# A change to a kernel

A Trainium2 kernel in raw Bass. Each change is traced through the code before it is run; then its result is given, and at the end why.

## The inputs

The reference program's inputs, by name, type and shape:

~~~text
x: float32 [4, 256, 256]
fside_BxSxS_0: float32 [4, 256, 256]
cond_512: float32 [4, 64]
L0_cond_w: float32 [256]
L0_cond_u: float32 [256]
L0_attn_Wq: float32 [2048, 256]
L0_attn_bq: float32 [2048]
L0_attn_Wk: float32 [512, 256]
L0_attn_bk: float32 [512]
L0_attn_Wv: float32 [512, 256]
L0_attn_bv: float32 [512]
L0_attn_Wo: float32 [256, 2048]
L0_attn_bo: float32 [256]
L0_attn_key_weights: float32 [32]
L0_cond2_w: float32 [256]
L0_cond2_u: float32 [256]
L0_ffn_gate_w: float32 [8, 256]
L0_ffn_w_gate: float32 [8, 256, 176]
L0_ffn_w_up: float32 [8, 256, 176]
L0_ffn_w_down: float32 [8, 176, 256]
L0_ffn_shgate_w: float32 [256]
L0_ffn_shw_gate: float32 [256, 352]
L0_ffn_shw_up: float32 [256, 352]
L0_ffn_shw_down: float32 [352, 256]
L1_cond_w: float32 [256]
L1_cond_u: float32 [256]
L1_attn_w1: float32 [320, 256]
L1_attn_b1: float32 [320]
L1_attn_conv_w: float32 [320, 320, 4]
L1_attn_conv_b: float32 [320]
L1_attn_wa: float32 [320, 320]
L1_attn_ba: float32 [320]
L1_attn_wx: float32 [320, 320]
L1_attn_bx: float32 [320]
L1_attn_lam: float32 [320]
L1_attn_w2: float32 [256, 320]
L1_attn_b2: float32 [256]
L1_cond2_w: float32 [256]
L1_cond2_u: float32 [256]
L1_ffn_wg: float32 [256, 8]
L1_ffn_fc1_w: float32 [8, 256, 1024]
L1_ffn_fc1_b: float32 [8, 1024]
L1_ffn_fc2_w: float32 [8, 1024, 256]
L1_ffn_fc2_b: float32 [8, 256]
L2_cond_w: float32 [256]
L2_cond_u: float32 [256]
L2_attn_Wq: float32 [256, 2048]
L2_attn_Wk: float32 [256, 2048]
L2_attn_Wv: float32 [256, 2048]
L2_attn_Wo: float32 [2048, 256]
L2_attn_bo: float32 [256]
L2_cond2_w: float32 [256]
L2_cond2_u: float32 [256]
L2_ffn_weight: float32 [256, 256]
L2_ffn_scale_weight: float32 [256]
L2_ffn_bias: float32 [256]
L3_cond_w: float32 [256]
L3_cond_u: float32 [256]
L3_attn_time_decay: float32 [256]
L3_attn_time_first: float32 [256]
L3_attn_time_mix_k: float32 [1, 1, 256]
L3_attn_time_mix_v: float32 [1, 1, 256]
L3_attn_time_mix_r: float32 [1, 1, 256]
L3_attn_Wk: float32 [256, 256]
L3_attn_Wv: float32 [256, 256]
L3_attn_Wr: float32 [256, 256]
L3_attn_Wo: float32 [256, 256]
L3_cond2_w: float32 [256]
L3_cond2_u: float32 [256]
L3_ffn_gate_w: float32 [8, 256]
L3_ffn_w_gate: float32 [8, 256, 176]
L3_ffn_w_up: float32 [8, 256, 176]
L3_ffn_w_down: float32 [8, 176, 256]
L3_ffn_sw_gate: float32 [256, 704]
L3_ffn_sw_up: float32 [256, 704]
L3_ffn_sw_down: float32 [704, 256]
L3_ffn_shared_gate_w: float32 [256, 1]
~~~

## The kernel

This version passes the check below. Parts that the changes do not touch are left out, as marked.

~~~python
from contextlib import ExitStack
import numpy as np
import concourse.bass as bass
from concourse import mybir
P = 128
NB, T, C = 4, 256, 256
NT = NB * T
CH = C // P
HALF = NT // 2
NL = 8
NP = CH * NB
TOGETHER = ((0,), (1,), (2,), (3,), (4,), (5, 6, 7))
# ... lines 13 to 41 left out
        self.eng, self.sem, self.base, self.n = eng, sem, 0, 0
# ... lines 43 to 47 left out
    def link(self, ins):
        self.mark(ins)
        self.wait()
    def enter(self, i, per):
        self.kept = self.base + self.n
        self.base, self.n, self.per = self.kept + i * per, 0, per
    def leave(self, count):
        assert self.n == self.per, (self.n, self.per)
        self.base, self.n = self.kept + count * self.per, 0
def build_program(nc, io, stages=8):
    outer = ExitStack()
    def sem(name):
        return outer.enter_context(nc.semaphore(name))
    def keep(name, shape, dt=F32):
        return outer.enter_context(nc.sbuf_tensor(name, shape, dt))
    xT = keep("xT", [P, CH, NT])
    xin = keep("xin", [P, CH, NT])
    fside = keep("fside", [P, CH, NT])
# ... lines 66 to 69 left out
    mod = keep("mod", [P, 3, CH, NT])
# ... lines 71 to 74 left out
    scan_inputs = ExitStack()
    ek, ekv, ek_back, ekv_back = (scan_inputs.enter_context(nc.sbuf_tensor(n, [P, CH, NT], F32))
# ... lines 77 to 85 left out
    exp_ready = sem("exp_ready")
    steps = {"dve": Steps(nc.vector, dve_steps_sem), "act": Steps(nc.scalar, act_steps_sem),
             "pool": Steps(nc.gpsimd, pool_steps_sem)}
    dstep, astep, pstep = steps["dve"], steps["act"], steps["pool"]
# ... lines 90 to 110 left out
    def piece_pool(pool, l, i, k):
        pool.wait_ge(euk_ready, turn_of(l, i) + 1)
        pool.wait_ge(scans_ready, turn_of(l, i) + 1)
        pstep.mark(pool.tensor_tensor(sums[:, k, :, :], scans[:, k, :, 0, :], scans[:, k, :, 1, :], ALU.add))
        pstep.link(pool.tensor_tensor(terms[:, k, 0, :], terms[:, k, 1, :], part(fside, i), ALU.mult))
        pool.tensor_tensor(sums[:, k, :, :], sums[:, k, :, :], terms[:, k, :, :], ALU.add).then_inc(sums_ready, 1)
    PIECE_POOL_STEPS = 2
    def piece_finish(dve, l, i, k):
        dve.wait_ge(sums_ready, turn_of(l, i) + 1)
        den = sums[:, k, 1, :]
        dstep.link(dve.tensor_scalar(den, den, 1e-8, None, ALU.max))
        dstep.link(dve.reciprocal(den, den))
        dstep.mark(dve.tensor_tensor(part(mod[:, l % 3], i), sums[:, k, 0, :], den, ALU.mult))
# ... lines 124 to 136 left out
    def condition_act(act, sig):
        for h in range(2):
            half = slice(h * HALF, (h + 1) * HALF)
            act.activation(sig[:, :, half], xT[:, :, half], ACT.Sigmoid).then_inc(sig_ready, 1)
    def condition_dve(dve, l, sig):
        dstep.wait()
        for b in range(NB):
            if b % 2 == 0:
                dve.wait_ge(sig_ready, 2 * l + b // 2 + 1)
            c = slice(b * T, (b + 1) * T)
            ins = dve.scalar_tensor_tensor(out=xin[:, :, c], in0=sig[:, :, c], scalar=gain[:, b:b + 1],
                                           in1=mod[:, l % 3, :, c], op0=ALU.mult, op1=ALU.mult)
        ins.then_inc(xin_ready, 1)
    tok_dram = nc.dram_tensor("token_scratch", (NT, C), F32, kind="Internal").ap()
    eo_dram = nc.dram_tensor("expert_out_scratch", (SLOTS, C), F32, kind="Internal").ap()
    def stage_first():
        with ExitStack() as st:
# ... lines 154 to 156 left out
            fmin = st.enter_context(nc.sbuf_tensor("fmin", [P, CH, NT], F32))
            s_vec, s_x, s_f, s_c, s_id = sem("ld_vecs"), sem("ld_x"), sem("ld_f"), sem("ld_cond"), sem("ld_ident")
            s_tfsum, s_tf, s_fmin, s_ek, s_wexp = (sem(n) for n in ("tf_sum", "tf", "f_min", "ek_rdy", "w_exp"))
# ... lines 160 to 171 left out
            def _(pool):
                pstep.link(pool.memset(scans[:, :, :, :, :], 0.0))
# ... lines 174 to 210 left out
    def stage_l0_attn(l):
        NU = L0_GROUP * NB
        NPROJ = 4 + 2 * L0_GROUP
        with ExitStack() as st:
            def sb(name, shape, dt=F32):
                return st.enter_context(nc.sbuf_tensor(name, shape, dt))
            sig = sb("sigA", [P, CH, NT])
# ... lines 218 to 224 left out
            kraw, kswap = sb("kraw", [P, NT]), sb("kswap", [P, NT])
            qraw, qswap = sb("qraw", [P, NT]), sb("qswap", [P, NT])
            t1, t2 = sb("t1", [P, NT]), sb("t2", [P, NT])
            kz = sb("kz", [P, NB, 2, T])
            vtok = sb("vtok", [P, 2 * NB, P])
            qr = sb("qr", [P, 2, NT])
# ... lines 231 to 233 left out
            oT = sb("oT", [P, L0_GROUP, NT])
# ... lines 235 to 240 left out
            names = ("w_kvq w_wo ld_rope proj_done proj_evac s_ready max_ready exp_done recip_ready norm_done "
                     "pt_ready pt_dve pt_act o_ready o_evac wo_done wo_added rope_done t1_ready swap_k swap_q "
                     "cols_ready colv_ready zeroed").split()
# ... lines 244 to 260 left out
            def _(sp):
# ... lines 262 to 268 left out
                def swap(n, j):
                    src, dst, done = (kraw, kswap, "swap_k") if j == 0 else (qraw, qswap, "swap_q")
                    sp.wait_ge(s["proj_evac"], NPROJ * n + (2 if j == 0 else group(j - 1) + 2))
                    for q in range(4):
                        sp.dma_start(dst[32 * q:32 * q + 32, :], src[32 * (q ^ 1):32 * (q ^ 1) + 32, :]) \
                            .then_inc(s[done], 16)
# ... lines 275 to 292 left out
            def _(pool):
# ... lines 294 to 298 left out
                def pair(c, more):
                    for u in range(NU):
# ... lines 301 to 305 left out
                        pstep.mark(pool.tensor_tensor(p1, p1, rs[:, 0:2].unsqueeze(2).to_broadcast([P, 2, T]), ALU.mult))
# ... lines 307 to 317 left out
                with pool.Fori(0, LAST) as c:
                    pstep.enter(c, 2 * PIECE_POOL_STEPS + NU)
                    pair(c, True)
                pstep.leave(LAST)
                pair(LAST, False)
            @block.scalar
            def _(act):
                def evac(n, g, out, **k):
                    act.wait_ge(s["proj_done"], NPROJ * n + g + 1)
                    act.activation(out, proj_bank(g)[:, :], ACT.Identity, **k).then_inc(s["proj_evac"], 1)
                def evac_k(n, h):
# ... lines 329 to 331 left out
                    evac(n, h, kraw[:, h * HALF:(h + 1) * HALF], bias=cols[:, 0:1])
                def evac_q(n, m, h):
                    if h == 0:
                        act.wait_ge(s["rope_done"], 5 * n + (1 if m == 0 else m + 2))
                    evac(n, group(m) + h, qraw[:, h * HALF:(h + 1) * HALF], scale=cols[:, 1 + m:2 + m],
                         bias=cols[:, 5 + m:6 + m])
                def evac_v(n, h):
                    evac(n, 4 + h, vtok[:, NB * h:NB * h + NB, :].rearrange("p a f -> p (a f)"))
# ... lines 340 to 386 left out
                condition_act(act, sig)
# ... lines 388 to 397 left out
            def _(dve):
# ... lines 399 to 407 left out
                def rope_sum(n, j):
                    swapped, done, count = (kswap, "swap_k", n + 1) if j == 0 else (qswap, "swap_q", 4 * n + j)
                    dve.wait_ge(s["rope_done"], 5 * n + j + 1)
                    dve.wait_ge(s[done], 64 * count)
                    dstep.link(dve.tensor_tensor(heads(t2[:, :], NB), heads(swapped[:, :], NB), sinb, ALU.mult))
                    dve.wait_ge(s["t1_ready"], 5 * n + j + 1)
                    if j == 0:
                        need(dve, s["s_ready"], NU * n)
                        for r in range(2):
                            h = slice(64 * r, 64 * r + 64)
# ... lines 418 to 470 left out
                condition_dve(dve, l, sig)
# ... lines 472 to 592 left out
    def route_act(act, lt, n):
        act.wait_ge(sub_ready, n)
        act.activation(lt[:, 1, :, :], lt[:, 1, :, :], ACT.Exp).then_inc(exp_ready, 1)
    def route_dve(dve, lt, one, rank, n):
# ... lines 597 to 599 left out
        dve.wait_ge(exp_ready, n)
# ... lines 601 to 612 left out
    moe_names = ("ld_gate router_done shared_ready comb_ready rows_done rows_ready gu_done silu_done prod_ready "
                 "hid_ready down_done gu0 gu1 dn0 dn1 x_hi x_lo gu_hi gu_lo dn_hi dn_lo").split()
    moe_sems = {n: sem("moe_" + n) for n in moe_names}
    moe_left = {n: 0 for n in moe_names}
    def stage_moe(l, name):
# ... lines 618 to 620 left out
        with ExitStack() as st:
            def sb(n, shape, dt=F32):
                return st.enter_context(nc.sbuf_tensor(name + n, shape, dt))
            sig = sb("sig", [P, CH, NT])
# ... lines 625 to 628 left out
            xin_hi, xin_lo = sb("xin_hi", [P, CH, NT], F32R), sb("xin_lo", [P, CH, NT], F32R)
# ... lines 630 to 634 left out
            wide = sig[:, :, :].rearrange("p c (t r) -> p c t r", t=8)
            rowsb = sig
            act_g = sb("actg", [P, 2, HALF])
            hid = sb("hid", [P, NCH, NT])
# ... lines 639 to 680 left out
            def next_split(split, ch, q):
                if q % 2 == 0 and not (isinstance(ch, int) and ch == NCH - 1):
                    split(ch + 1, (q // 2 + 1) % 2)
# ... lines 684 to 696 left out
            def _(pool):
                def weigh(ch, which):
                    after(pool, "prod_ready", 2 * ch + 2)
# ... lines 700 to 709 left out
                with pool.Fori(1, half) as i:
                    pstep.enter(i - 1, PIECE_POOL_STEPS if more else 0)
# ... lines 712 to 714 left out
                pstep.leave(half - 1)
# ... lines 716 to 722 left out
            def _(act):
# ... lines 724 to 727 left out
                def dn_split(ch, k, n):
# ... lines 729 to 734 left out
                    for h in range(2):
                        half = slice(h * HALF, (h + 1) * HALF)
                        act.activation(hid_hi[:, k, half], hid_of(ch)[:, half], ACT.Identity).then_inc(s["dn_hi"], 1)
                condition_act(act, sig)
# ... lines 739 to 747 left out
                def silu(ch, h, i, q):
                    next_split(gu_split, ch, q)
                    after(act, "gu_done", 2 * ch + h + 1)
                    after(act, "prod_ready", 2 * ch + h - 1)
# ... lines 752 to 762 left out
            def _(dve):
# ... lines 764 to 766 left out
                def dn_split(ch, k, n):
                    for h in range(2):
                        half = slice(h * HALF, (h + 1) * HALF)
# ... lines 770 to 774 left out
                condition_dve(dve, l, sig)
# ... lines 776 to 795 left out
                def multiply(ch, h, i, q):
                    next_split(gu_split, ch, q)
                    after(dve, "silu_done", 2 * ch + h + 1)
                    dve.tensor_tensor(hid[:, ds(ch, 1), h * HALF:(h + 1) * HALF].rearrange("p a t -> p (a t)"),
                                      act_g[:, h, :], ps_u[:, h, :], ALU.mult).then_inc(s["prod_ready"], 1)
# ... lines 801 to 811 left out
            def _(pe):
# ... lines 813 to 819 left out
                def gate_up(ch, k, n):
                    after(pe, "gu_lo", ch + 1)
                    for h in range(2):
                        after(pe, "prod_ready", 2 * ch + h - 1)
# ... lines 824 to 853 left out
            left.update(ld_gate=32, gu_done=2 * NCH, silu_done=2 * NCH, prod_ready=2 * NCH, hid_ready=NCH, down_done=NCH)
# ... lines 855 to 859 left out
    def stage_l1_attn(l):
# ... lines 861 to 863 left out
        with ExitStack() as st:
            def sb(n, shape, dt=F32):
                return st.enter_context(nc.sbuf_tensor("R_" + n, shape, dt))
            sig = sb("sig", [P, CH, NT])
# ... lines 868 to 873 left out
            conv = sb("conv", [P, RC, NT])
            rec = sb("rec", [P, RC, NT])
            inp = sb("inp", [P, RC, NT])
            mul = sb("mul", [P, RC, NT])
            lam = sb("lam", [P, 6, RC])
            ps = st.enter_context(nc.psum_tensor("R_ps", [P, 8, HALF], F32))
            names = ("ld_w1 ld_conv ld_gate ld_w2 zeroed done evac lam_ln "
                     "lam_ready a2_ready one_minus root_ready ix_ready scan_ready out_read").split()
# ... lines 882 to 884 left out
            h512 = lambda h: slice(h * HALF, (h + 1) * HALF)
# ... lines 886 to 893 left out
            def _(pool):
                pool.memset(hid[:, :, :, :], 0.0)
                pstep.link(pool.memset(hid2[:, :, :], 0.0))
                pstep.link(pool.memset(conv[64:P, 2, :], 0.0))
                pool.memset(inp[64:P, 2, :], 0.0).then_inc(s["zeroed"], 1)
                block_pool(pool, l + 1)
                for h in range(2):
                    pool.wait_ge(s["evac"], G_GATE + 6 * (h + 1))
                    for f in range(RC):
                        n = rows[f]
                        ins = pool.tensor_tensor(inp[0:n, f, h512(h)], inp[0:n, f, h512(h)], conv[0:n, f, h512(h)], ALU.mult)
                        if f == RC - 2:
                            pstep.link(ins)
# ... lines 907 to 909 left out
            def _(act):
                condition_act(act, sig)
# ... lines 912 to 916 left out
                for h in range(2):
                    for f in range(RC):
                        g = 3 * h + f
                        act.wait_ge(s["done"], g + 1)
# ... lines 921 to 927 left out
                        ins.then_inc(s["evac"], 1)
                for h in range(2):
                    for f in range(RC):
# ... lines 931 to 933 left out
                        act.wait_ge(s["done"], g + 1)
                        act.activation(conv[0:n, f, h512(h)], ps[0:n, g % 8, :], ACT.Identity,
                                       bias=vec("convb", f)[0:n, :]).then_inc(s["evac"], 1)
                for h in range(2):
                    for f in range(RC):
                        for j, (dst, b) in enumerate(((rec, "ba"), (inp, "bx"))):
                            g, n = G_GATE + 6 * h + 2 * f + j, rows[f]
                            act.wait_ge(s["done"], g + 1)
                            act.activation(dst[0:n, f, h512(h)], ps[0:n, g % 8, :], ACT.Sigmoid,
                                           bias=vec(b, f)[0:n, :]).then_inc(s["evac"], 1)
                act.wait_ge(s["lam_ready"], 1)
                act.wait_ge(s["evac"], G_OUT)
# ... lines 946 to 961 left out
            def _(dve):
                lv = vecs[:, VEC["lam"][0]:VEC["lam"][0] + RC]
                condition_dve(dve, l, sig)
# ... lines 965 to 976 left out
                for h in range(2):
# ... lines 978 to 982 left out
                    for f in range(RC):
                        n = rows[f]
                        for b in (2 * h, 2 * h + 1):
                            c = slice(b * T, (b + 1) * T)
                            ins = dve.tensor_tensor_scan(inp[0:n, f, c], rec[0:n, f, c], mul[0:n, f, c], 0.0, ALU.mult, ALU.add)
                    ins.then_inc(s["scan_ready"], 1)
                for h in range(2):
                    for m in range(CH):
                        dve.wait_ge(s["done"], G_OUT + 2 * h + m + 1)
# ... lines 992 to 995 left out
            def _(pe):
                group = [0]
                def product(pairs, n):
                    g = group[0]
                    group[0] += 1
                    if g >= 8:
                        pe.wait_ge(s["evac"], g - 7)
                    for i, (w, x) in enumerate(pairs):
                        ins = pe.matmul(ps[0:n, g % 8, :], w, x, start=(i == 0), stop=(i == len(pairs) - 1))
                    ins.then_inc(s["done"], 1)
# ... lines 1006 to 1011 left out
                for h in range(2):
                    pe.wait_ge(s["evac"], 3 * (h + 1))
                    b = slice(2 * h, 2 * h + 2)
                    for f in range(RC):
                        c = slice(f * P, f * P + rows[f])
# ... lines 1017 to 1019 left out
                for h in range(2):
                    pe.wait_ge(s["evac"], G_CONV + 3 * (h + 1))
                    for f in range(RC):
                        c = slice(f * P, f * P + rows[f])
# ... lines 1024 to 1030 left out
    def stage_l1_ffn(l):
        HC = FF // P
        with ExitStack() as st:
            def sb(n, shape, dt=F32):
                return st.enter_context(nc.sbuf_tensor("E_" + n, shape, dt))
            tok = sb("tok", [P, 8, C])
            sig = tok[:, :, :].rearrange("p a b -> p (a b)").rearrange("p (c t) -> p c t", c=CH)
# ... lines 1038 to 1045 left out
            before = sb("before", [P, NE * 16])
# ... lines 1047 to 1062 left out
            names = ("ld_gate ld_fc2b fc1_0 fc1_1 fc2_0 fc2_1 router_done x_turned tok_ready tok_stored "
                     "before_ready count_done same_ready token_done token_ready slot_ready rows0 rows1 rows2 rows3 "
                     "rows_turned dT_act dT_dve fc1_done gelu_done fc2_done eo_ready eo_st0 eo_st1 bias_ready "
                     "y_ready y_turned").split()
# ... lines 1067 to 1100 left out
            def _(pool):
                pool.wait_ge(s["tok_stored"], 16)
                pool.wait_ge(s["token_ready"], 1)
                for i in range(16):
                    pool.indirect_dma_start(out=rows[:, i, :], out_offset=None, in_=tok_dram,
                                            in_offset=bass.IndirectOffsetOnAxis(ap=tokeni[:, i:i + 1], axis=0),
                                            bounds_check=NT - 1, oob_is_err=False).then_inc(s[f"rows{i // 4}"], 16)
                with pool.Fori(0, NE // 2) as j:
                    pstep.enter(j, 2 * PIECE_POOL_STEPS)
                    for k in range(2):
                        piece_pool(pool, l + 1, 2 * j + k, k)
                pstep.leave(NE // 2)
# ... lines 1113 to 1121 left out
            def _(act):
                act.sem_inc(s["gelu_done"], HC // 2)
                condition_act(act, sig)
# ... lines 1125 to 1157 left out
            def _(dve):
                dve.sem_inc(s["eo_ready"], 2)
                condition_dve(dve, l, sig)
# ... lines 1161 to 1309 left out
    def stage_l2_attn(l):
# ... lines 1311 to 1313 left out
        with ExitStack() as st:
            def sb(n, shape, dt=F32):
                return st.enter_context(nc.sbuf_tensor("K_" + n, shape, dt))
            sig = sb("sig", [P, CH, NT])
# ... lines 1318 to 1326 left out
            xin_hi, xin_lo = sb("xin_hi", [P, CH, NT], F32R), sb("xin_lo", [P, CH, NT], F32R)
# ... lines 1328 to 1335 left out
            names = ("wqkv0 wqkv1 wo0 wo1 zeroed q_done q_evac kvp_done kvp_evac kv_done kv_evac o_done quot_ready "
                     "t_done t_evac t_low y_done y_added x_hi x_lo w_hi w_lo wo_hi wo_lo").split()
# ... lines 1338 to 1355 left out
            def next_split(split, j, i):
                if j % 2 == 0 and not (isinstance(i, int) and 2 * i + j // 2 == PAIRS - 1):
                    split(2 * i + j // 2 + 1, 1 - j // 2, i + j // 2)
# ... lines 1359 to 1371 left out
            def _(pool):
                pstep.mark(pool.memset(kv[:, :, :, :], 0.0))
                pool.memset(vs[:, :, :, :, HD:HS], 1.0).then_inc(s["zeroed"], 1)
                def split(p, k, n):
                    pool.wait_ge(s["w_hi"], p + 1)
                    pool.tensor_tensor(wqkv_lo[:, k, :, :], wqkv[:, k, :, :], wqkv_hi[:, k, :, :],
                                       ALU.subtract).then_inc(s["w_lo"], 1)
# ... lines 1379 to 1381 left out
                def parts(i):
                    for j in range(0, PER, 2):
                        next_split(split, j, i)
# ... lines 1385 to 1387 left out
                split(0, 0, 0)
                with pool.Fori(0, ITER - 1) as i:
                    pstep.enter(i, 3 * PIECE_POOL_STEPS)
                    parts(i)
                pstep.leave(ITER - 1)
                parts(ITER - 1)
            @block.scalar
            def _(act):
                def split(p, k, n):
                    act.wait_ge(s[f"wqkv{k}"], 16 * n + 16)
                    need(act, s["kvp_done"], 4 * (p - 1))
                    act.activation(wqkv_hi[:, k, :, :], wqkv[:, k, :, :], ACT.Identity).then_inc(s["w_hi"], 1)
# ... lines 1400 to 1403 left out
                condition_act(act, sig)
                split(0, 0, 0)
# ... lines 1406 to 1409 left out
                def step(n, j, i):
# ... lines 1411 to 1424 left out
                    next_split(split, j, i)
# ... lines 1426 to 1434 left out
            def _(dve):
# ... lines 1436 to 1438 left out
                condition_dve(dve, l, sig)
# ... lines 1440 to 1450 left out
                def step(n, j, i):
                    dve.wait_ge(s["kv_done"], n + 1)
                    need(dve, s["o_done"], n - 1)
                    for r in range(2):
                        h = slice(HD * r, HD * r + HD)
# ... lines 1456 to 1531 left out
                def step(n, j, i):
                    first = isinstance(n, int)
                    if j % 2 == 0:
                        pe.wait_ge(s["w_lo"], 2 * i + j // 2 + 1)
                    if first and n < 2:
                        pe.wait_ge(s["x_lo"], n + 1)
                    queries(n, j)
                    if not (first and n < 1):
                        weighted(n - 1, (j + 3) % 4)
                    keys_values(n, j, 0)
                    if not (first and n < 2):
                        k = (j + 2) % 4
                        if k % 2 == 0:
                            pe.wait_ge(s["wo_lo"], 2 * i + 1 if j >= 2 else 2 * i)
                        pe.wait_ge(s["t_low"], n - 1)
                        output(n - 2, k, 0)
                    keys_values(n, j, 1)
                    if not (first and n < 1):
                        turn(n - 1)
                    if not (first and n < 2):
                        output(n - 2, (j + 2) % 4, 1)
                    key_value(n, j)
                loop(pe, step)
                weighted(STEPS - 1, 3)
                pe.wait_ge(s["wo_lo"], PAIRS)
                pe.wait_ge(s["t_low"], STEPS - 1)
                for ch in range(CH):
                    output(STEPS - 2, 2, ch)
                turn(STEPS - 1)
                pe.wait_ge(s["t_low"], STEPS)
                for ch in range(CH):
                    output(STEPS - 1, 3, ch)
    def stage_l2_ffn(l):
        with ExitStack() as st:
            sig = st.enter_context(nc.sbuf_tensor("F_sig", [P, CH, NT], F32))
            w = st.enter_context(nc.sbuf_tensor("F_w", [P, CH, C], F32))
            scaled = st.enter_context(nc.sbuf_tensor("F_scaled", [P, 4, HALF], F32))
            ps = st.enter_context(nc.psum_tensor("F_ps", [P, 4, HALF], F32))
            s = {n: sem("F_" + n) for n in ("ld_w", "done", "scaled")}
            block = st.enter_context(nc.Block())
            half = lambda h: slice(h * HALF, (h + 1) * HALF)
            @block.sync
            def _(sp):
                sp.dma_start(w[:, :, :], io["l2_w"]).then_inc(s["ld_w"], 16)
            @block.scalar
            def _(act):
                condition_act(act, sig)
                for g in range(4):
                    act.wait_ge(s["done"], g + 1)
                    act.activation(scaled[:, g, :], ps[:, g, :], ACT.Identity, scale=vec("fscale", g % 2),
                                   bias=vec("fbias", g % 2)).then_inc(s["scaled"], 1)
            @block.vector
            def _(dve):
                condition_dve(dve, l, sig)
                for g in range(4):
                    dve.wait_ge(s["scaled"], g + 1)
                    x = xT[:, g % 2, half(g // 2)]
                    dstep.mark(dve.tensor_tensor(x, x, scaled[:, g, :], ALU.add))
            @block.tensor
            def _(pe):
                pe.wait_ge(s["ld_w"], 16)
                pe.wait_ge(xin_ready, l + 1)
                for g in range(4):
                    m = g % 2
                    for k in range(CH):
                        ins = pe.matmul(ps[:, g, :], w[:, k, m * P:(m + 1) * P], xin[:, k, half(g // 2)],
                                        start=(k == 0), stop=(k == CH - 1))
                    ins.then_inc(s["done"], 1)
    def stage_l3_attn(l):
        LOW = -1.0e38
        with ExitStack() as st:
            def sb(n, shape, dt=F32):
                return st.enter_context(nc.sbuf_tensor("V_" + n, shape, dt))
            sig = sb("sig", [P, CH, NT])
            w = sb("w", [P, 4, CH, C])
            mixed = sb("mixed", [P, 3, CH, NT])
            rest = sb("rest", [P, 8])
            k, v, r = sb("k", [P, CH, NT]), sb("v", [P, CH, NT]), sb("r", [P, CH, NT])
            top = sb("top", [P, CH, NB, T + 1])
            num = sb("num", [P, CH, NB, T + 1])
# ... lines 1612 to 1624 stand in the diff
            @block.gpsimd
            def _(pool):
                for ch in range(CH):
                    pool.wait_ge(s["exp_ready"], 2 * ch + 1)
# ... lines 1629 to 1634 stand in the diff
                act.activation(rest[:, 6:8], vecs[:, VEC["decay"][0]:VEC["decay"][0] + 2], ACT.Exp).then_inc(s["w_exp"], 1)
                act.wait_ge(xin_ready, l + 1)
# ... lines 1637 to 1653 stand in the diff
                dve.memset(top[:, :, :, 0:1], LOW)
                dve.memset(num[:, :, :, 0:1], 0.0)
                dve.memset(den[:, :, :, 0:1], 0.0)
                dstep.link(dve.tensor_scalar(rest[:, 0:6], vecs[:, VEC["mk"][0]:VEC["mk"][0] + 6], -1.0, 1.0, ALU.mult, ALU.add))
                for j in range(3):
                    for ch in range(CH):
                        dve.wait_ge(s["scaled"], 2 * j + ch + 1)
                        m = wave(mixed[:, j, ch, :])[:, :, 1:T]
                        ins = dve.scalar_tensor_tensor(out=m, in0=wave(xin[:, ch, :])[:, :, 0:T - 1],
                                                       scalar=rest[:, 2 * j + ch:2 * j + ch + 1], in1=m, op0=ALU.mult, op1=ALU.add)
# ... lines 1664 to 1670 stand in the diff
                    for b in range(NB):
                        ins = dve.tensor_tensor_scan(top[:, ch, b, 1:T + 1], decayed.to_broadcast([P, T]),
                                                     k[:, ch, b * T:(b + 1) * T], LOW, ALU.add, ALU.max)
                    dstep.link(ins)
                    before, after = top[:, ch, :, 0:T], top[:, ch, :, 1:T + 1]
                    dve.scalar_tensor_tensor(out=wave(keep1[:, ch, :]), in0=before, scalar=decayed, in1=after,
                                             op0=ALU.add, op1=ALU.subtract)
                    dve.tensor_tensor(wave(keep2[:, ch, :]), kc, after, ALU.subtract).then_inc(s["diff_ready"], 1)
                    dstep.link(dve.scalar_tensor_tensor(out=wave(out2[:, ch, :]), in0=kc, scalar=first, in1=before,
                                                        op0=ALU.add, op1=ALU.max))
                    dstep.link(dve.tensor_tensor(wave(out1[:, ch, :]), before, wave(out2[:, ch, :]), ALU.subtract))
                    dve.scalar_tensor_tensor(out=wave(out2[:, ch, :]), in0=kc, scalar=first, in1=wave(out2[:, ch, :]),
                                             op0=ALU.add, op1=ALU.subtract).then_inc(s["diff_ready"], 1)
                for ch in range(CH):
                    dve.wait_ge(s["exp_ready"], 2 * ch + 1)
# ... lines 1686 to 1706 stand in the diff
                    x = xT[:, g // 2, half(g % 2)]
                    dstep.mark(dve.tensor_tensor(x, x, ps[:, (12 + g) % 8, :], ALU.add))
            @block.tensor
            def _(pe):
                pe.wait_ge(s["ld_w"], 16)
                for g in range(16):
                    j, m, h = g // 4, g // 2 % 2, g % 2
                    if j < 3:
                        pe.wait_ge(s["mixed"], j + 1)
                    elif g == 12:
                        pe.wait_ge(s["rwkv_ready"], 2)
                    if g >= 8:
                        pe.wait_ge(s["evac"], g - 7)
                    for c in range(CH):
                        src = mixed[:, j, c, half(h)] if j < 3 else r[:, c, half(h)]
                        ins = pe.matmul(ps[:, g % 8, :], w[:, j, c, m * P:(m + 1) * P], src, start=(c == 0), stop=(c == CH - 1))
                    ins.then_inc(s["done"], 1)
    def stage_last():
        with ExitStack() as st:
            stored = sem("stored")
            block = st.enter_context(nc.Block())
            @block.sync
            def _(sp):
                sp.dma_start(io["yT"], xT[:, :, :]).then_inc(stored, 16)
                sp.wait_ge(stored, 16)
    if stages >= 1:
        stage_l0_attn(0)
    if stages >= 2:
        stage_moe(1, "L0")
    if stages >= 3:
        stage_l1_attn(2)
    if stages >= 4:
# ... lines 1739 to 1749 stand in the diff
    outer.close()
def chunks(a, axis, n):
    pad = [(0, 0)] * a.ndim
    pad[axis] = (0, n * P - a.shape[axis])
    a = np.pad(a, pad)
    return a.reshape(a.shape[:axis] + (n, P) + a.shape[axis + 1:])
def features(a):
    n = -(-a.shape[0] // P)
    return chunks(a, 0, n).transpose(1, 0, 2)
def columns(v, n):
    return chunks(v.reshape(-1), 0, n).T
def lay_out(i):
    f = np.float32
    out = {}
    tokens = lambda a: a.reshape(NT, C).T.reshape(CH, P, NT).transpose(1, 0, 2)
    out["xT"], out["fT"] = tokens(i["x"]), tokens(i["fside_BxSxS_0"])
    out["cond"] = np.broadcast_to(i["cond_512"], (P, NB, 64))
    out["ident"] = np.eye(P, dtype=f)
    conds = ["L0_cond", "L0_cond2", "L1_cond", "L1_cond2", "L2_cond", "L2_cond2", "L3_cond", "L3_cond2"]
    pieces = {
        "w": np.concatenate([columns(i[c + "_w"], CH) for c in conds], 1),
        "u": np.repeat(np.concatenate([columns(i[c + "_u"], CH) for c in conds], 1), NB, axis=1),
        "bq": i["L0_attn_bq"].reshape(4, 2, 4, HD).transpose(1, 3, 0, 2).reshape(P, 16),
        "kw": np.repeat(i["L0_attn_key_weights"].reshape(4, 2, 4).transpose(1, 0, 2), HD, axis=0).reshape(P, 16),
        "bk": columns(i["L0_attn_bk"], 4), "bv": columns(i["L0_attn_bv"], 4), "bo0": columns(i["L0_attn_bo"], 2),
        "b1": columns(np.concatenate([i["L1_attn_b1"], i["L1_attn_b1"][2 * P:]]), 3), "convb": columns(i["L1_attn_conv_b"], 3),
        "ba": columns(i["L1_attn_ba"], 3), "bx": columns(i["L1_attn_bx"], 3), "lam": columns(i["L1_attn_lam"], 3),
        "b2": columns(i["L1_attn_b2"], 2), "fc1b": columns(i["L1_ffn_fc1_b"], NE * FF // P),
        "bo2": columns(i["L2_attn_bo"], 2), "fscale": columns(i["L2_ffn_scale_weight"], 2),
        "fbias": columns(i["L2_ffn_bias"], 2), "decay": columns(i["L3_attn_time_decay"], 2),
        "first": columns(i["L3_attn_time_first"], 2), "mk": columns(i["L3_attn_time_mix_k"], 2),
        "mv": columns(i["L3_attn_time_mix_v"], 2), "mr": columns(i["L3_attn_time_mix_r"], 2),
    }
    out["vecs"] = np.concatenate([pieces[n] for n in VEC], 1)
    inv = (f(1.0) / f(10000.0) ** (np.arange(0, HD, 2, dtype=f) / f(HD))).astype(f)
    ang = np.arange(T, dtype=f)[None, :] * inv[:, None]
    cos, sin = np.cos(ang), np.sin(ang)
    out["rope"] = np.stack([np.concatenate([cos] * 4), np.concatenate([-sin, sin] * 2)], 1).astype(f)
    out["mask"] = np.where(np.arange(T)[None, :] - P > np.arange(P)[:, None], f(NEG), f(0))
    wq = i["L0_attn_Wq"].reshape(4, 2, 4, HD, CH, P).transpose(0, 5, 2, 4, 1, 3).reshape(4, P, 1024)
    wk = i["L0_attn_Wk"].reshape(4, P, CH, P).transpose(0, 3, 2, 1).reshape(4, P, 256)
    wv = i["L0_attn_Wv"].reshape(4, P, CH, P).transpose(0, 3, 2, 1).reshape(4, P, 256)
    wo = i["L0_attn_Wo"].reshape(C, 4, 2, 4, HD).transpose(1, 2, 4, 3, 0).reshape(4, P, 1024)
    out["w_l0a"] = np.concatenate([wk, wv, wq, wo], 2)
    for name, sh in (("L0", ("shw_gate", "shw_up", "shw_down")), ("L3", ("sw_gate", "sw_up", "sw_down"))):
        g = lambda n: i[f"{name}_ffn_{n}"]
        shared = g("shgate_w" if name == "L0" else "shared_gate_w").reshape(C, 1)
        out[name + "_gate"] = features(np.concatenate([g("gate_w").T, shared], 1))
        n = -(-g(sh[0]).shape[1] // P)
        up = []
        for a, b in (("w_gate", sh[0]), ("w_up", sh[1])):
            experts = g(a).reshape(NE, C, EH * NE // P, P // NE).transpose(1, 2, 0, 3).reshape(C, -1, P)
            m = np.concatenate([experts, chunks(g(b), 1, n)], 1)
            up.append(m.reshape(CH, P, -1, P).transpose(2, 1, 0, 3).reshape(-1, P, 2 * P))
        experts = g("w_down").reshape(NE, EH * NE // P, P // NE, C).transpose(1, 0, 2, 3).reshape(-1, P, C)
        down = np.concatenate([experts, chunks(g(sh[2]), 0, n)], 0)
        out[name + "_w"] = np.concatenate(up + [down], 2)
    out["rank"] = np.broadcast_to(np.arange(NE, 0, -1, dtype=f), (P, 8, NE))
    w1 = i["L1_attn_w1"].T
    out["l1_w1"] = features(np.concatenate([w1, w1[:, 2 * P:]], 1))
    cw = i["L1_attn_conv_w"].transpose(2, 1, 0)
    full = cw[:, :2 * P].reshape(TAPS * CH, P, R1)
    half = cw[:, 2 * P:].reshape(2, P, R1)
    out["l1_conv"] = np.concatenate([full, half], 0).transpose(1, 0, 2)
    out["l1_gate"] = np.stack([features(i["L1_attn_wa"].T), features(i["L1_attn_wx"].T)], 1)
    out["l1_w2"] = features(i["L1_attn_w2"].T)
    out["l1_wg"] = features(i["L1_ffn_wg"])
    n16, later = 2 * NT // P, np.arange(P)[:, None] > np.arange(P)[None, :]
    carry = np.broadcast_to(np.arange(n16) > 0, (NE, n16)).reshape(-1)
    slots = np.broadcast_to(np.arange(NE) * CAP, (n16, NE)).reshape(-1)
    out["seq"] = np.stack([np.where(later, f(-1), f(0)), np.ones((P, P), f), np.broadcast_to(carry, (P, P)),
                           np.broadcast_to(slots, (P, P))], 1).astype(f)
    tokens_of = np.arange(P)[:, None] + P * (np.arange(n16) % (NT // P))[None, :]
    out["ids"] = np.concatenate([np.broadcast_to(np.arange(CAP), (P, CAP)), tokens_of], 1).astype(f)
    out["l1_fc1"] = i["L1_ffn_fc1_w"].reshape(NE, CH, P, FF).transpose(0, 2, 1, 3).reshape(NE, P, CH * FF)
    out["l1_fc2"] = i["L1_ffn_fc2_w"].reshape(NE, FF // P, P, C).transpose(0, 2, 1, 3).reshape(NE, P, FF // P * C)
    out["l1_fc2b"] = i["L1_ffn_fc2_b"].reshape(1, NE * C)
    w = np.stack([i["L2_attn_" + n].reshape(CH, P, L2_PAIRS, P) for n in ("Wq", "Wk", "Wv")], 3)
    out["l2_wqkv"] = w.transpose(2, 1, 0, 3, 4).reshape(L2_PAIRS, P, CH * 3 * P)
    out["l2_wo"] = i["L2_attn_Wo"].reshape(L2_PAIRS, P, C)
# ... lines 1830 to 1832 left out
def kernel(**inputs):
# ... lines 1834 to 1839 left out
    io["yT"] = nc.dram_tensor("yT_dram", (P, CH, NT), F32, kind="ExternalOutput").ap()
# ... lines 1841 to 1843 left out
    return y.transpose(1, 0, 2).reshape(C, NT).T.reshape(NB, T, C)
~~~

## The check

Each version is built for the chip and then run in the instruction-level simulator with its race detector on. The run must end, and the outputs must be finite and agree with the reference within bounds. A version can fail by a data race, a semaphore race, a deadlock, NaN or inf, wrong values, a read of memory that it has not written, or a refusal by the build. The simulator fills memory that was never written with NaN and refuses most reads of bytes that still belong to an earlier tile. The race detector takes semaphore waits and drains, with what follows from them, as order. Queue order serves between TensorE's matmuls and transposes, except in the row-tile case below; on another engine it does not order a compute instruction's write after an earlier compute instruction's read, whatever the distance. It also counts as data races, when nothing orders them, two engines on one PSUM bank and 32-partition quadrant, reads included; two matmuls from different row tiles of one tiling mode into one bank and quadrant; and two Pool instructions in which different Q7 cores both read or both write the same 16 partitions, the cores being counted from each operand's start partition. A wait on an engine's compute instruction covers its earlier compute instructions. Most reads of SBUF or PSUM bytes last written under another tensor's name are refused, padding included.

## Change 1, to the kernel above

~~~diff
--- before.py
+++ after.py
@@ -1612,13 +1612,13 @@
             den = sb("den", [P, CH, NB, T + 1])
             grow = sb("grow", [P, CH, NT])
             ps = st.enter_context(nc.psum_tensor("V_ps", [P, 8, HALF], F32))
-            names = "ld_w w_exp scaled mixed done evac diff_ready exp_ready prod_ready rwkv_ready".split()
+            keep1, keep2 = sb("keep1", [P, CH, NT]), sb("keep2", [P, CH, NT])
+            out1, out2 = sb("out1", [P, CH, NT]), sig
+            names = "ld_w w_exp scaled mixed done evac diff_ready exp_ready prod_ready num_ready top_ready rwkv_ready".split()
             s = {n: sem("V_" + n) for n in names}
             block = st.enter_context(nc.Block())
             half = lambda h: slice(h * HALF, (h + 1) * HALF)
             wave = lambda x: x.rearrange("p (b t) -> p b t", b=NB)
-            keep1, keep2 = mixed[:, 0], mixed[:, 1]
-            out1, out2 = mixed[:, 2], sig
             @block.sync
             def _(sp):
                 sp.dma_start(w[:, :, :, :], io["l3_w"]).then_inc(s["ld_w"], 16)
@@ -1629,6 +1629,14 @@
                     pool.tensor_tensor(grow[:, ch, :], keep2[:, ch, :], v[:, ch, :], ALU.mult).then_inc(s["prod_ready"], 1)
                     pool.wait_ge(s["exp_ready"], 2 * ch + 2)
                     pool.tensor_tensor(k[:, ch, :], out2[:, ch, :], v[:, ch, :], ALU.mult).then_inc(s["prod_ready"], 1)
+                pool.wait_ge(s["prod_ready"], 2 * CH)
+                pool.wait_ge(s["evac"], 12)
+                for ch in range(CH):
+                    pool.wait_ge(s["num_ready"], ch + 1)
+                    n = num[:, ch, :, 0:T]
+                    pstep.link(pool.tensor_tensor(n, n, wave(out1[:, ch, :]), ALU.mult))
+                    pstep.link(pool.tensor_tensor(n, n, wave(k[:, ch, :]), ALU.add))
+                    pool.tensor_tensor(wave(r[:, ch, :]), wave(r[:, ch, :]), n, ALU.mult).then_inc(s["top_ready"], 1)
             @block.scalar
             def _(act):
                 condition_act(act, sig)
@@ -1637,17 +1645,21 @@
                 for j, n in enumerate(("mk", "mv", "mr")):
                     for ch in range(CH):
                         act.activation(mixed[:, j, ch, :], xin[:, ch, :], ACT.Identity, scale=vec(n, ch)).then_inc(s["scaled"], 1)
-                for g in range(12):
+                def evac(g):
                     dst, ch, h = (k, v, r)[g // 4], g // 2 % 2, g % 2
                     act.wait_ge(s["done"], g + 1)
                     act.activation(dst[:, ch, half(h)], ps[:, g % 8, :], ACT.Sigmoid if g >= 8 else ACT.Identity) \
                         .then_inc(s["evac"], 1)
+                for g in range(8):
+                    evac(g)
                 for ch in range(CH):
                     for j, pair in enumerate(((keep1, keep2), (out1, out2))):
                         act.wait_ge(s["diff_ready"], 2 * ch + j + 1)
                         for x in pair:
                             ins = act.activation(x[:, ch, :], x[:, ch, :], ACT.Exp)
                         ins.then_inc(s["exp_ready"], 1)
+                for g in range(8, 12):
+                    evac(g)
             @block.vector
             def _(dve):
                 condition_dve(dve, l, sig)
@@ -1664,7 +1676,6 @@
                     ins.then_inc(s["mixed"], 1)
                 dve.wait_ge(s["w_exp"], 1)
                 dstep.link(dve.tensor_scalar(rest[:, 6:8], rest[:, 6:8], -1.0, None, ALU.mult))
-                dve.wait_ge(s["done"], 12)
                 dve.wait_ge(s["evac"], 4)
                 for ch in range(CH):
                     decayed, first, kc = rest[:, 6 + ch:7 + ch], vec("first", ch), wave(k[:, ch, :])
@@ -1686,21 +1697,21 @@
                     dve.wait_ge(s["prod_ready"], 2 * ch + 1)
                     for b in range(NB):
                         c = slice(b * T, (b + 1) * T)
-                        dve.tensor_tensor_scan(num[:, ch, b, 1:T + 1], keep1[:, ch, c], grow[:, ch, c], 0.0, ALU.mult, ALU.add)
+                        ins = dve.tensor_tensor_scan(num[:, ch, b, 1:T + 1], keep1[:, ch, c], grow[:, ch, c], 0.0,
+                                                     ALU.mult, ALU.add)
+                    ins.then_inc(s["num_ready"], 1)
+                    for b in range(NB):
+                        c = slice(b * T, (b + 1) * T)
                         ins = dve.tensor_tensor_scan(den[:, ch, b, 1:T + 1], keep1[:, ch, c], keep2[:, ch, c], 0.0,
                                                      ALU.mult, ALU.add)
                     dstep.link(ins)
                     dve.wait_ge(s["exp_ready"], 2 * ch + 2)
-                    n, d = num[:, ch, :, 0:T], den[:, ch, :, 0:T]
-                    e1, e2 = wave(out1[:, ch, :]), wave(out2[:, ch, :])
-                    dve.tensor_tensor(n, n, e1, ALU.mult)
+                    d, e1, e2 = den[:, ch, :, 0:T], wave(out1[:, ch, :]), wave(out2[:, ch, :])
                     dstep.link(dve.tensor_tensor(d, d, e1, ALU.mult))
                     dve.wait_ge(s["prod_ready"], 2 * ch + 2)
-                    dve.tensor_tensor(n, n, wave(k[:, ch, :]), ALU.add)
                     dstep.link(dve.tensor_tensor(e2, d, e2, ALU.add))
                     dstep.link(dve.reciprocal(e2, e2))
-                    dve.wait_ge(s["evac"], 12)
-                    dstep.link(dve.tensor_tensor(e2, n, e2, ALU.mult))
+                    dve.wait_ge(s["top_ready"], ch + 1)
                     dve.tensor_tensor(r[:, ch, :], r[:, ch, :], out2[:, ch, :], ALU.mult).then_inc(s["rwkv_ready"], 1)
                 for g in range(4):
                     dve.wait_ge(s["done"], 12 + g + 1)
@@ -1739,11 +1750,11 @@
         stage_l1_ffn(3)
     if stages >= 5:
         stage_l2_attn(4)
+    scan_inputs.close()
     if stages >= 6:
         stage_l2_ffn(5)
     if stages >= 7:
         stage_l3_attn(6)
-    scan_inputs.close()
     if stages >= 8:
         stage_moe(7, "L3")
     stage_last()
~~~

### Trace

1. The diff, hunk by hunk.
   - Hunk 1: `keep1`, `keep2` and `out1` become own SBUF tensors of [P, CH, NT] instead of views of `mixed`. `out2` stays `sig`. Semaphores `num_ready` and `top_ready` are added.
   - Hunk 2: Pool gains a second loop that updates `num` and multiplies it into `r`.
   - Hunk 3: ACT evacuates groups 0 to 7, then does the exponentials, then groups 8 to 11.
   - Hunk 4: DVE loses `wait_ge(s["done"], 12)`.
   - Hunk 5: DVE scans `num` first and increments `num_ready`. It drops its numerator work and the wait on evac 12, and waits on `top_ready` before the product with `out2`.
   - Hunk 6: `scan_inputs.close()` moves to before `stage_l2_ffn`.

2. Hunk 1, first writers. One [P, 2, 1024] fp32 tensor is 8192 bytes per partition, so the three add 24576. For each ch DVE writes `wave(keep1[:, ch, :])`, `wave(keep2[:, ch, :])` and `wave(out1[:, ch, :])`, each 4 x 256 = 1024 columns. Both ch are done before any reader passes `diff_ready` for that ch. Every byte is written under its own name before ACT reads it.

3. Hunk 1, `sig` as `out2`. Can DVE overwrite `sig` while `condition_dve` still reads it? The last instruction there increments `xin_ready`. ACT waits on `xin_ready` at l + 1 before the activations that raise `scaled`, and DVE waits on `scaled` up to 6. That chain reaches back to the last read of `sig`.

4. Space. The stage gains 24 KiB, and the four scan inputs give back 4 x 8 = 32 KiB before it is allocated, so live bytes in `stage_l3_attn` fall by 8 KiB. The allocator's treatment of that hole is not printed. The old code closed the same stack between stages too.

5. Hunk 6, late users of `ek` and its companions. Does any layer still scan after `stage_l2_attn`? `TOGETHER` ends in `(5, 6, 7)`, and the L2 Pool loop has `pstep.enter(i, 3 * PIECE_POOL_STEPS)`, three pieces per iteration. `stage_l2_ffn` has no Pool block and no piece call. All of `stage_l3_attn` is visible with the diff and calls none either. `condition_dve` reads only `mod`. The last scan therefore precedes the new close. The tensors that may take the bytes, such as `F_sig` and `F_w`, are written by ACT or DMA before they are read.

6. Hunk 2, Pool's new loop with CH = 2. At entry `wait_ge(prod_ready, 4)` holds after its own four products, numbered grow0, k0, grow1, k1, so `k` is complete. The first loop also waited on exp_ready 4, so `out1` is complete for both ch. `evac >= 12` covers `r`.
   - ch = 0: `num_ready >= 1` is raised by the b = 3 scan of ch 0, which covers b = 0 to 2. Column 0 comes from `dve.memset(num[:, :, :, 0:1], 0.0)`, earlier on DVE and covered by the following `dstep.link`. So 0:T holds written data.
   - `n = n * out1` is linked, `n = n + k` is linked, then `r = r * n` increments `top_ready`. Each read after a write has a wait between, as the Trainium skill asks for dependencies between Pool instructions on different cores.
   - ch = 1 uses other bytes and needs `num_ready >= 2`.
   All operands are SBUF and start at partition 0, so the cores line up with their own 16 partitions. `pstep` is outside any loop here, so its count grows by 4 in Python and in the machine alike.

7. Does the first Pool loop read `v` too early? It waits on exp_ready 1. ACT raises that after evac(7) in its own order, and a wait on an engine's compute instruction covers its earlier compute instructions, so groups 4 to 7, all of `v`, have landed. The write of `k[:, ch, :]` waits on exp_ready 2ch + 2, which follows diff_ready 2ch + 2, which follows DVE's last read of `kc`. Ordered.

8. Hunk 3, possible cycle. ACT's exponentials need diff_ready 1 to 4. DVE produces these after `evac >= 4` and `w_exp`, both already issued by ACT. PE groups 8 to 11 need mixed 3 and evac 1 to 4. ACT then evacuates 8 to 11, giving evac 12. Pool's wait on evac 12 comes after all its prod_ready increments, so DVE is not starved meanwhile. DVE at ch = 0 raises `num_ready` 1 before it waits on `top_ready` 1; at ch = 1 it raises 2 before waiting on 2. PE group 12 waits on rwkv_ready 2, which no earlier PE group feeds. No cycle.

9. PSUM banks. Group 8 writes bank 0 after evac 1, group 11 bank 3 after evac 4. Late evacuations read banks 0 to 3 while groups 12 to 15 use banks 4 to 7 with evac 5 to 8 waited. DVE reads bank 4 + g after done 13 + g, and PE is by then in a later bank or past its last group. No two engines share a bank unordered.

10. Hunk 4. What did done 12 protect? PE read `mixed` while DVE was about to overwrite its views. With separate tensors DVE does not write `mixed` after the mix. The only remaining old overlay, `sig`, is not a PE operand. The removal leaves nothing open.

11. Hunk 5 on DVE. The `den` link follows the last scan, so `d * e1` reads finished data. `e1` is read by DVE and Pool together, with no writer. `e2 = d + e2` overwrites `out2` after prod_ready 2ch + 2, Pool's last read of it. `reciprocal` is linked before the wait on `top_ready`. DVE then reads `r`: ACT wrote it, Pool waited on evac 12 and rewrote it, and DVE waits on Pool. PE waits on rwkv_ready 2. DVE does not touch `num` after `num_ready`.

12. Values and semaphores. The old result was r * ((n * e1 + k) / (d * e1 + e2)); the new one is (r * n') * reciprocal, equal up to rounding. A product of numerator before division could only overflow if n' were huge; the exponents subtract a running maximum, so it is bounded by the scan. Each new semaphore has one incrementing engine and monotone waits.

13. Weighing. No fault was found. The riskiest new access is Pool's in-place update of `num` and `r`, closed by `pool.wait_ge(s["num_ready"], ch + 1)`, `pool.wait_ge(s["evac"], 12)` and `dve.wait_ge(s["top_ready"], ch + 1)`. The residual doubt is allocation after the early close. The forecast is that the version passes.

Verdict before the run: it passes the check (chance of passing: 91 in 100).

### Result

The version passed the check.

## Why change 1 passed

A near version was refused by the build:

~~~text
AssertionError: ran out of SBUF while allocating tensor V_keep2 (dt.float32[128, 2, 1024]); need 8192B, have 4160B (base=225184, top=229344)
  line 1852, in kernel: build_program(nc, io)
  line 1756, in build_program: stage_l3_attn(6)
  line 1615, in stage_l3_attn: keep1, keep2 = sb("keep1", [P, CH, NT]), sb("keep2", [P, CH, NT])
  line 1604, in sb: return st.enter_context(nc.sbuf_tensor("V_" + n, shape, dt))
~~~

From that version to this one:

~~~diff
--- before.py
+++ after.py
@@ -1751,9 +1751,9 @@
     if stages >= 5:
         stage_l2_attn(4)
+    scan_inputs.close()
     if stages >= 6:
         stage_l2_ffn(5)
     if stages >= 7:
         stage_l3_attn(6)
-    scan_inputs.close()
     if stages >= 8:
         stage_moe(7, "L3")
~~~

The easiest place to break was space. `keep1, keep2` and `out1` stop being views of `mixed` and become three tensors of 2 x 1024 x 4 = 8192 bytes per partition, 24576 in all. The line that pays for them is `scan_inputs.close()`, moved ahead of `stage_l2_ffn(5)`: it returns `ek`, `ekv`, `ek_back` and `ekv_back`, 32768 bytes, so the live total in `stage_l3_attn` falls by 8192.

The near version differs only in that line's place. There `V_keep1` fitted and `V_keep2` failed: "need 8192B, have 4160B". `keep2` and `out1` still needed 16384, so it was 12224 short. With 32768 returned, 4160 + 32768 - 16384 = 20544 would remain.

The deciding limit comes from the message: base 225184 plus 4160 gives top 229344. These read as addresses: the top lies 32 bytes under the SBUF page's 224 KiB active (229376), and where that page's 16 KiB scratch sits is not shown, so its roughly 208 KiB usable is not contradicted.

The early close is safe on the printed code: `stage_l2_ffn` and `stage_l3_attn` contain no piece call, so nothing there reads the scan inputs.

The new data flow holds through `pool.wait_ge(s["num_ready"], ch + 1)`, `pool.wait_ge(s["evac"], 12)` and `dve.wait_ge(s["top_ready"], ch + 1)`. The run settles nothing about a chip.

The trace in hindsight. The forecast was right. Step 4 decided it: 24576 added, 32768 returned, with steps 5 and 6 closing the early close and Pool's update.

Step 2 is false in "Both ch are done before any reader passes `diff_ready` for that ch": `diff_ready` 1 comes when only ch 0's `keep1` and `keep2` are written, and that suffices.

Step 9 is false in "Late evacuations read banks 0 to 3 while groups 12 to 15 use banks 4 to 7": group 12 waits on `rwkv_ready` 2, which needs evac 12, so they cannot overlap.

Step 8 is false in "which no earlier PE group feeds": `rwkv_ready` 2 needs evac 12, so PE groups 8 to 11 feed it. There is still no cycle, because those groups come before group 12 in PE's queue. Step 5 is false in "`condition_dve` reads only `mod`": it also reads `sig` and `gain`, but no scan input, so its conclusion stands.

The result settles step 4's doubt about the hole: the allocation succeeded. Step 5 rested partly on the left-out L2 scan lines.

To carry over. When views of a shared buffer become tensors of their own, total the bytes added against those released before that allocation, and check that nothing uses the released tensors after the earlier close and that their last uses are ordered before the first writes of the tensors that take their bytes.
